# A change to a kernel

A Trainium2 kernel in raw Bass. Each change is traced through the code before it is run; then its result is given, and at the end why.

## The inputs

From the reference program:

~~~python
kernel_name = 'mk_flamingo_gated_d2_seqx_r8_1e4a97'
~~~

The reference program's inputs, by name, type and shape:

~~~text
x: float32 [16, 256, 128]
ctx_1024: float32 [16, 64, 128]
mask_BxS2_if1: int32 [16, 64]
mask_BxS2_ik0: int32 [16, 64]
g_xattn: float32 [2]
g_ffn: float32 [2]
L0_xattn_Wq: float32 [128, 128]
L0_xattn_Wk: float32 [128, 128]
L0_xattn_Wv: float32 [128, 128]
L0_xattn_Wo: float32 [128, 128]
L0_ffn_wqkv: float32 [2, 128, 1536]
L0_ffn_q_scale: float32 [2, 64]
L0_ffn_k_scale: float32 [2, 64]
L0_ffn_wo: float32 [2, 512, 128]
L0_ffn_ln_g: float32 [2, 128]
L0_ffn_ln_b: float32 [2, 128]
L0_ffn_w1: float32 [2, 128, 682]
L0_ffn_b1: float32 [2, 682]
L0_ffn_w2: float32 [2, 341, 128]
L0_ffn_b2: float32 [2, 128]
L1_xattn_Wq: float32 [128, 128]
L1_xattn_bq: float32 [128]
L1_xattn_Wk: float32 [128, 128]
L1_xattn_bk: float32 [128]
L1_xattn_Wv: float32 [128, 128]
L1_xattn_bv: float32 [128]
L1_xattn_Wfc: float32 [128, 128]
L1_xattn_bfc: float32 [128]
L1_ffn_router_w: float32 [8, 128]
L1_ffn_w1: float32 [128, 1536]
L1_ffn_w2: float32 [1536, 128]
~~~

## The kernel

This version passes the check below. Parts that the changes do not touch are left out, as marked.

~~~python
from contextlib import ExitStack
import numpy as np
import concourse.bass as bass
from concourse import mybir
F32 = mybir.dt.float32
F32R = mybir.dt.float32r
BF16 = mybir.dt.bfloat16
I32 = mybir.dt.int32
U32 = mybir.dt.uint32
ALU = mybir.AluOpType
ACT = mybir.ActivationFunctionType
AX_X = mybir.AxisListType.X
P = 128
D = 128
B, S, SC = 16, 256, 64
T = B * S // P
UPS = S // P
XH, XD = 16, 8
XP = XH // 2
HALF = D // 2
LH, LD, WIN = 8, 64, 64
LP = LH // 2
INNER = LH * LD
QK_SCALE = 8
ROOT_SHIFT = 16
NORM_FLOOR = 1e-24
HID = 341
HCH = [128, 128, 85]
EW = [128] * 4 + [256] * 4
# ... lines 30 to 35 stand in the diff
def position_tables():
    f = np.float32
    half = np.arange(0, LD, 2, dtype=f)
    inv = f(1.0) / np.power(f(10000.0), half / f(LD))
    t = np.arange(S, dtype=f)
    fr = t[:, None] * inv[None, :]
    fr = np.concatenate([fr, fr], -1)
    base = (half + f(0.4 * LD)) / f(1.4 * LD)
    power = (t - f(S // 2)) / f(WIN // 2)
    sc = np.power(base[None, :], power[:, None])
    sc = np.concatenate([sc, sc], -1).astype(f)
    cos, sin = np.cos(fr).astype(f), np.sin(fr).astype(f)
    sgn = np.concatenate([-np.ones(LD // 2, f), np.ones(LD // 2, f)])
    up = f(2.0 ** (ROOT_SHIFT // 2))
    c = np.stack([cos * sc * f(QK_SCALE), cos / sc], 1) * up
    s = np.stack([sin * sc * sgn * f(QK_SCALE), sin / sc * sgn], 1) * up
    lay = lambda a: a.reshape(UPS, P, 2, LD).transpose(1, 0, 2, 3).reshape(P, -1).astype(f)
    return lay(c), lay(s)
def constants():
# ... lines 55 to 64 left out
    half = (p[:, None] // SC == np.arange(2)[None, :]).astype(f)
# ... lines 66 to 82 left out
def after(eng, sem, count):
    if count > 0:
        eng.wait_ge(sem, count)
def settle(eng, totals):
    for sem, count in totals:
        eng.wait_ge(sem, count)
class Shared:
# ... lines 90 to 97 left out
        self.ident = c32[:, 0:P]
# ... lines 99 to 119 left out
        self.kT = [sb(f"kT{l}", 2 * B * SC, F32R) for l in range(2)]
        self.vall = [sb(f"vall{l}", B * D) for l in range(2)]
# ... lines 122 to 127 left out
        self.mw1, self.mw2 = sb("mw1", 2 * HID), sb("mw2", 3 * D)
        self.vec = sb("vec", 8)
# ... lines 130 to 132 left out
    def sem(self, name):
        return self.ctx.enter_context(self.nc.semaphore(name))
# ... lines 135 to 138 left out
def load_twice(eng, dst, src, signal):
    for e in range(2):
        eng.dma_start(dst.rearrange("p (i e c) -> p i e c", i=2, e=2)[:, :, e, :], src.rearrange("p (i c) -> p i c", i=2))\
            .then_inc(signal, 16)
def load_bias_twice(eng, dst, src, signal):
    for e in range(2):
        for i in range(2):
            eng.dma_start(dst[HALF * e:HALF * e + HALF, i:i + 1], col(src[HALF * i:HALF * i + HALF])).then_inc(signal, 16)
class Phase:
    def __init__(self, g, name):
        self.g, self.name = g, name
        self.mem, self.taken = ExitStack(), [{}, {}]
    def sb(self, label, cols, dt=F32, rows=P):
        return self.mem.enter_context(self.g.nc.sbuf_tensor(f"{self.name}_{label}", [rows, cols], dt))
    def many(self, label, n, cols, dt=F32):
        return [self.sb(f"{label}{i}", cols, dt) for i in range(n)]
    def bank(self, label, at, n=1):
        with ExitStack() as mem:
            if at:
                mem.enter_context(self.g.nc.psum_tensor(f"{self.name}_{label}_below", [P, 512 * at], F32))
            return mem.enter_context(self.g.nc.psum_tensor(f"{self.name}_{label}", [P, 512 * n], F32))
    def take(self, pe, l, label):
        for sem, count in self.taken[l][label]:
            pe.wait_ge(sem, count)
    def close(self):
        self.mem.close()
def load_attention_weights(eng, g, l, part):
    a, (i, j) = g.a, divmod(part - 2, 3)
    if part == 0:
        src, dst = a["L0_ffn_wqkv"][l], g.wqkv[:, :]
    elif part == 1:
        src, dst = a["L0_ffn_wo"][l].rearrange("(c p) d -> p c d", p=P), g.lwo[:, :].rearrange("p (c d) -> p c d", d=D)
    else:
        v, lo = a[("L0_ffn_q_scale", "L0_ffn_k_scale")[i]][l], (LD * i, 2 * LD + LD * i, 2 * LD + LD * i + LD // 2)[j]
        of = (slice(0, LD), slice(LD // 2, LD), slice(0, LD // 2))[j]
        src, dst = v[of].partition_broadcast(P), g.scl[:, lo:lo + of.stop - of.start]
    eng.dma_start(dst, src).then_inc(g.s_aw, 16)
def load_mlp_weights(sp, g, l):
    a, bias = g.a, g.a["L0_ffn_b1"][l]
    sp.dma_start(g.mw1[:, :], a["L0_ffn_w1"][l]).then_inc(g.s_mw, 16)
    sp.dma_start(g.vec[:, 0:1], col(a["L0_ffn_ln_g"][l])).then_inc(g.s_mw, 16)
    sp.dma_start(g.vec[:, 1:2], col(a["L0_ffn_ln_b"][l])).then_inc(g.s_mw, 16)
    for c, k in enumerate(HCH):
        sp.dma_start(g.mw2[0:k, D * c:D * c + D], a["L0_ffn_w2"][l][P * c:P * c + k, :]).then_inc(g.s_mw, 16)
        sp.dma_start(g.vec[0:k, 2 + c:3 + c], col(bias[P * c:P * c + k])).then_inc(g.s_mw, 16)
        sp.dma_start(g.vec[0:k, 5 + c:6 + c], col(bias[HID + P * c:HID + P * c + k])).then_inc(g.s_mw, 16)
    sp.dma_start(g.mw2[HCH[2]:HCH[2] + 1, 2 * D:3 * D], a["L0_ffn_b2"][l].rearrange("(o d) -> o d", o=1)).then_inc(g.s_mw, 16)
# ... lines 186 to 191 left out
class Norm:
    def __init__(self, g, name):
        self.g = g
        self.s_st, self.s_rs, self.s_nm = (g.sem(f"{name}_{i}") for i in ("stats", "rstd", "norm"))
    def stats(self, v, k, t, src):
        after(v, self.s_nm, k - 1)
        v.bn_stats(t[:, 0:6], src).then_inc(self.s_st, 1)
        v.wait_ge(self.s_st, 2 * k + 1)
        v.bn_aggr(t[:, 6:8], t[:, 0:6]).then_inc(self.s_st, 1)
# ... lines 201 to 209 left out
class Setup(Phase):
# ... lines 211 to 225 left out
        self.ps_a, self.ps_b, self.ps_c = self.bank("ps_a", 0, 2), self.bank("ps_b", 2, 2), self.bank("ps_c", 6, 2)
# ... lines 227 to 234 left out
    def load_x(self, sp, i):
        lo, hi = self.x_parts[i:i + 2]
# ... lines 237 to 306 left out
    def copy_k(self, act, l, i):
        act.wait_ge(self.s_k, 2 * l + i + 1)
        act.activation(self.g.kT[l][:, B * SC * i:B * SC * i + B * SC], self.ps_k[l][i][:, :], ACT.Identity,
                       bias=self.g.bk[:, i:i + 1] if l else 0.0).then_inc(self.s_ks, 1)
# ... lines 311 to 374 left out
    def gpsimd(self, p, l, s):
# ... lines 376 to 380 left out
        c, wait = divmod(s - 2 * T - 8, 3)
        if 0 <= c < 8 and not wait:
            at, keys = slice(512 * (c % 4), 512 * (c % 4) + 512), slice(512 * (c % 2), 512 * (c % 2) + 512)
# ... lines 384 to 395 left out
LAG = 8
class Cross(Phase):
# ... lines 398 to 406 left out
        self.h, self.hT = self.many("h", 2, D), self.many("hT", 2, D)
# ... lines 408 to 411 left out
        self.st, self.stat = self.many("st", 4, 32), self.many("stat", 2, 2 * XH)
        self.banks = []
# ... lines 414 to 423 left out
    def tensor(self, pe, l, s):
        g = self.g
        ps_s, ps_t, ps_x, ps_q, ps_o, ps_w = self.banks[l]
        n = s - 3
        if 0 <= n < T:
# ... lines 429 to 439 left out
            rows = HALF + 1 if l or n % 2 else P
            for i in range(2):
                dst, at, half = ps_s[:, 512 * i:512 * i + 512], slice(512 * i, 512 * i + 512), slice(P * i, P * i + P)
# ... lines 443 to 513 left out
    def scalar(self, act, l, s):
        g = self.g
        _, ps_t, ps_x, ps_q, ps_o, ps_w = self.banks[l]
# ... lines 517 to 574 left out
    def vector(self, v, l, s):
        g = self.g
        ps_s, _, _, ps_q, ps_o, ps_w = self.banks[l]
# ... lines 578 to 640 left out
        if 0 <= n < T:
# ... lines 642 to 644 left out
            up = slice(0, HALF)
# ... lines 646 to 653 left out
    def roots(self, p, l, n):
        t, lo, hi = self.st[n % 4], 0 if n < T else 1, 2 if not l and n >= LAG else 1
        k = self.rooted(l, n) - 3
        both = t[:, 12:16].rearrange("p (a b) -> p a b", b=2)
# ... lines 658 to 663 left out
        p.tensor_scalar(t[:, 16 + lo:16 + hi], both[:, lo:hi, 1], 1e-5, None, ALU.add).then_inc(self.s_rs, 1)
# ... lines 665 to 671 left out
    def gpsimd(self, p, l, s):
        g = self.g
        if s == -3:
            for t in self.vpair:
                p.memset(t[:, :], 0.0).then_inc(self.s_z, 1)
            p.wait_ge(self.s_z, 4 if l else 2)
            if l:
                for t in self.vpair:
                    p.tensor_copy(t[:, :].rearrange("p (r c) -> p r c", c=32)[:, :, 16:18],
                                  g.halves.unsqueeze(1).broadcast_to([P, XP, 2])).then_inc(self.s_z, 1)
                p.wait_ge(self.s_z, 6)
# ... lines 683 to 685 left out
        if l and s == -3:
            p.wait_ge(self.setup.s_wo[1], 32)
            p.wait_ge(self.setup.s_tanh, 1)
            p.tensor_scalar(g.bfc[:, :], g.bfc[:, :], g.tg[:, 1:2], None, ALU.mult).then_inc(self.s_xb, 1)
        n = s - 4
        if l and 0 <= n < T:
            p.wait_ge(self.s_xb, n + 1)
            p.wait_ge(self.s_hn, T + n + 1)
            p.tensor_tensor(tok(g.x, n), tok(g.x, n), g.bfc[:, :], ALU.add).then_inc(self.s_xb, 1)
        n = s - 3
        if 0 <= n < T and n % 2 == 0:
# ... lines 697 to 702 left out
            for i in range(2):
# ... lines 704 to 706 left out
                dst = self.vpair[b % 2][SC * i:SC * i + SC, :].rearrange("p (r c) -> p r c", c=32)
                p.tensor_copy(dst[:, :, XD * i:XD * i + XD], src).then_inc(self.s_vb, 1)
            p.wait_ge(self.s_vb, base + 2)
            if not l:
                p.tensor_tensor(self.vpair[b % 2][:, :].rearrange("p (r c) -> p r c", c=32)[:, :, 16:18],
                                g.halves.unsqueeze(1).broadcast_to([P, XP, 2]),
                                g.maskc[:, b:b + 1].unsqueeze(2).broadcast_to([P, XP, 2]), ALU.mult).then_inc(self.s_vb, 1)
        n = s - 1
        if 0 <= n < T:
            k, b = T * l + n, n // 2
            blk, keys, own, rows = ((self.khm, g.kTm, g.own_pad, HALF + 1), (self.khl, g.kT[l], g.own, P))[n % 2]
# ... lines 718 to 735 left out
def load_shifted(sp, h, s_d, src, n, k):
    r = n % UNROLL
    sp.dma_start(h[r][:, 0:64], src[:, D * n:D * n + 64]).then_inc(s_d[r], 16)
    sp.dma_start(h[r][1:P, 64:D], src[0:P - 1, D * n + 64:D * n + D]).then_inc(s_d[r], 16)
    if n % 2:
        sp.dma_start(h[r][0:1, 64:D], src[P - 1:P, D * n - 64:D * n]).then_inc(s_d[r], 16)
def landed(k):
    return (48 if k % 2 else 32) * (k // UNROLL + 1)
class Local(Phase):
    def __init__(self, g):
        super().__init__(g, "a")
        self.mem = g.ctx
        self.s_tab, self.s_z, self.s_h, self.s_hc, self.s_vc, self.s_t, self.s_kc, self.s_s, self.s_en, self.s_et, self.s_o, \
            self.s_oc, self.s_y, self.s_yc, self.s_qk, self.s_v, self.s_sq, self.s_r, self.s_ss, self.s_n, self.s_hr, \
            self.s_wh, self.s_wr, self.s_nq, self.s_qc, self.s_mx, self.s_e, self.s_ec, self.s_rt = (g.sem(f"a_{i}") for i in (
                "tab", "z", "h", "hc", "vc", "t", "kc", "s", "en", "et", "o", "oc", "y", "yc", "qk", "v", "sq", "r", "ss", "n",
                "hr", "wh", "wr", "nq", "qc", "mx", "e", "ec", "rt"))
        self.s_d, self.s_vx = [g.sem(f"a_d{i}") for i in range(UNROLL)], [g.sem(f"a_vx{i}") for i in range(4)]
# ... lines 754 to 756 left out
        self.hT, self.hTr = self.many("hT", UNROLL, D, F32R), self.many("hTr", UNROLL, D, F32R)
# ... lines 758 to 760 left out
        self.stat = self.many("stat", UNROLL, 64)
        self.banks = []
        for l, (qk, t, a, b, s) in enumerate(((0, 2, 4, 5, 6), (6, 2, 0, 1, 4))):
            self.banks.append([self.bank(f"ps_qk{l}", qk, 2), self.bank(f"ps_t{l}", t, 2), self.bank(f"ps_a{l}", a),
                               self.bank(f"ps_b{l}", b), self.bank(f"ps_s{l}", s, 2)])
    def late(self):
        self.mem = ExitStack()
        self.qT = self.many("qT", 2, LP * P)
        self.kTr = self.many("kTr", 2, LP * S)
        self.vt, self.vx = self.many("vt", UNROLL, INNER), self.many("vx", 2, INNER)
        self.e, self.eT = self.many("e", 2, LP * 2 * P), self.many("eT", 2, LP * 2 * P)
        self.oT = self.many("oT", 2, INNER)
    def sync(self, sp, l, s):
        if s == -2 and not l:
            sp.wait_ge(self.s_z, 2)
        n = s + 2
        if 0 <= n < T:
            k = T * l + n
            if l:
                sp.wait_ge(self.mlp.s_yc, n + 1)
            else:
                sp.wait_ge(self.cross.s_yn, n + 1)
            after(sp, self.s_h, k - UNROLL + 1)
            load_shifted(sp, self.h, self.s_d, self.g.y, n, k)
        n = s - 4
        if 0 <= n < T:
            k, u, b = T * l + n, n % 2, n // 2
            rows = slice(0, WIN) if u else slice(WIN, P)
            sp.wait_ge(self.s_vc, k + 1)
            after(sp, self.s_o, k - 2 - u)
# ... lines 791 to 797 stand in the diff
    def project_h(self, pe, dst, n, lo):
        h, hr = self.hT[n % UNROLL], self.hTr[n % UNROLL]
        pe.matmul(dst, h[:, :], self.wqh[:, lo:lo + 512], start=True, stop=False)
        pe.matmul(dst, h[:, :], self.wqr[:, lo:lo + 512], start=False, stop=False)
        return pe.matmul(dst, hr[:, :], self.wqh[:, lo:lo + 512], start=False, stop=True)
    def scores(self, pe, ps_s, pair, e, x, u, b):
        rows, at = slice(LD * e, LD * e + LD), P * (LP * e + pair)
        ky = self.kTr[b % 2][rows, S * pair:S * pair + S].rearrange("p (w k) -> p w k", k=WIN)
        own, other = local_keys(2 * u + x)
        if other is None:
            ky = ky[:, own:own + 1, :].broadcast_to([LD, 2, WIN])
        elif other < own:
            ky = ky[:, other:own + 1, :][:, ::-1, :]
        else:
            ky = ky[:, own:other + 1, :]
        dst = ps_s[WIN * x:WIN * x + WIN, at:at + P].rearrange("p (w k) -> p w k", k=WIN)
        return pe.matmul(dst, self.qT[u][rows, P * pair + WIN * x:P * pair + WIN * x + WIN], ky, start=False, stop=(pair == LP - 1))
    def tensor(self, pe, l, s):
        g = self.g
        ps_qk, ps_t, ps_a, ps_b, ps_s = self.banks[l]
        end = T * l + T
        if s == 0:
            if not l:
                settle(pe, self.setup.totals())
            pe.wait_ge(self.s_wh, l + 1)
# ... lines 823 to 832 left out
        if 0 <= n < T:
# ... lines 834 to 836 left out
            pe.wait_ge(self.s_hc, min(k + 7, end))
# ... lines 838 to 841 left out
            m.then_inc(self.s_y, 1)
# ... lines 843 to 861 left out
        if 0 <= n < T:
            k = T * l + n
            pe.wait_ge(self.s_hc, k + 1)
# ... lines 865 to 871 left out
        if 0 <= n < T:
# ... lines 873 to 882 left out
            m.then_inc(self.s_t, 1)
        n = s
        if 0 <= n < T:
            k = T * l + n
            pe.wait_ge(self.s_d[n % UNROLL], landed(k))
# ... lines 888 to 892 left out
            pe.transpose(ps_a[:, 0:P], self.h[n % UNROLL][:, :], g.ident).then_inc(self.s_h, 1)
# ... lines 894 to 925 left out
    def scalar(self, act, l, s):
        g = self.g
        ps_qk, ps_t, ps_a, ps_b, ps_s = self.banks[l]
        if s == -3:
# ... lines 930 to 932 left out
            act.activation(self.wqh[:, :], g.wqkv[:, :], ACT.Copy).then_inc(self.s_wh, 1)
        n = s - 4
        if 0 <= n < T:
# ... lines 936 to 938 left out
            act.activation(self.vt[n % UNROLL][:, :], ps_b[:, :], ACT.Copy).then_inc(self.s_vc, 1)
        n = s - 2
        if 0 <= n < T:
# ... lines 942 to 945 left out
            act.activation(t[:, 32:48], t[:, 32:48], ACT.Relu, bias=g.floor_down).then_inc(self.s_rt, 1)
# ... lines 947 to 958 left out
        if 0 <= n < T:
            k, u, b = T * l + n, n % 2, n // 2
            act.wait_ge(self.s_t, k + 1)
            after(act, self.s_s, k - 2)
            act.activation(self.kTr[b % 2][:, :].rearrange("p (r t) -> p r t", t=S)[:, :, P * u:P * u + P],
                           ps_t[:, 512:1024].rearrange("p (r t) -> p r t", t=P), ACT.Copy).then_inc(self.s_kc, 1)
        n = s - 2
        if 0 <= n < T:
            k, t = T * l + n, self.stat[n % UNROLL]
            act.wait_ge(self.s_rt, 3 * k + 2)
            act.activation(t[:, 48:64], t[:, 32:48], ACT.Exp, scale=-0.5).then_inc(self.s_rt, 1)
        n = s
        if 0 <= n < T:
# ... lines 972 to 974 left out
            act.activation(self.hT[n % UNROLL][:, :], ps_a[:, 0:P], ACT.Copy).then_inc(self.s_hc, 1)
        n = s - 4
        if 0 <= n < T:
# ... lines 978 to 980 left out
            for i in range(2 * LP):
                e, pair = divmod(i, LP)
                root = 48 + 2 * pair + e
                act.activation(self.e[n % 2][:, P * i:P * i + P], ps_s[:, P * i:P * i + P], ACT.Exp, bias=stat[:, 24 + i:25 + i],
                               scale=stat[:, root:root + 1], accum_out=stat[:, 8 + i:9 + i]).then_inc(self.s_e, 1)
# ... lines 986 to 992 left out
        if 0 <= n < T:
# ... lines 994 to 996 left out
            act.activation(self.eT[n % 2][:, :], ps_t[:, :], ACT.Copy).then_inc(self.s_ec, 1)
    def rotate(self, v, ps_qk, n, k, i):
        nt, at, u = UPS * 2 * LD, slice(INNER * i, INNER * i + INNER), n % 2
        qk, out1, out2 = (t[:, at].rearrange("p (h d) -> p h d", d=LD) for t in (ps_qk, self.rot[u], self.rot2))
        lo = 2 * LD * u + LD * i
        cos_, sin_ = self.rtab[:, lo:lo + LD], self.rtab[:, nt + lo:nt + lo + LD]
        v.tensor_tensor(out1, qk, cos_.unsqueeze(1).broadcast_to([P, LH, LD]), ALU.mult).then_inc(self.s_r, 1)
# ... lines 1004 to 1007 left out
    def vector(self, v, l, s):
        g = self.g
        ps_qk, ps_t, ps_a, ps_b, ps_s = self.banks[l]
        nt = UPS * 2 * LD
        if s == -3:
# ... lines 1013 to 1015 left out
            for u in range(UPS):
                for i, src in enumerate((g.cos_t, g.sin_t)):
                    w = 2 * LD
                    v.tensor_tensor(self.rtab[:, nt * i + w * u:nt * i + w * u + w], src[:, w * u:w * u + w],
                                    g.scl[:, w * i:w * i + w], ALU.mult).then_inc(self.s_tab, 1)
            v.wait_ge(self.s_tab, 4 * (l + 1))
        if s == -2:
            v.wait_ge(self.s_wh, l + 1)
            v.tensor_tensor(self.wqr[:, :], g.wqkv[:, :], self.wqh[:, :], ALU.subtract).then_inc(self.s_wr, 1)
# ... lines 1025 to 1030 left out
        if 0 <= n < T:
            v.wait_ge(self.s_y, T * l + n + 1)
            v.tensor_tensor(tok(g.y, n), ps_a[:, 0:D], tok(g.y, n), ALU.add).then_inc(self.s_yc, 1)
# ... lines 1034 to 1041 left out
        if 0 <= n < T:
# ... lines 1043 to 1049 left out
            v.tensor_tensor(stat[:, 24:32].rearrange("p (e r) -> p e r", e=2), stat[:, 0:8].rearrange("p (e r) -> p e r", e=2),
                            stat[:, 48:56].rearrange("p (r e) -> p e r", e=2), ALU.mult).then_inc(self.s_mx, 1)
        n = s - 3
        if 0 <= n < T:
            k = T * l + n
            v.wait_ge(self.s_t, k + 1)
# ... lines 1056 to 1071 left out
        if 0 <= n < T:
            k, r = T * l + n, n % UNROLL
            v.wait_ge(self.s_hc, k + 1)
            after(v, self.s_v, k - UNROLL + 1)
            v.tensor_tensor(self.hTr[r][:, :], ps_a[:, 0:P], self.hT[r][:, :], ALU.subtract).then_inc(self.s_hr, 1)
# ... lines 1077 to 1083 left out
    def clear(self, p):
        for t in self.h[::UPS]:
            p.memset(t[0:1, 64:D], 0.0).then_inc(self.s_z, 1)
        p.wait_ge(self.s_z, 2)
    def gpsimd(self, p, l, s):
        g = self.g
        if s == -3 and not l:
            settle(p, self.setup.totals())
            self.clear(p)
            self.mlp.clear(p)
        n = s - 2
        if 0 <= n < T:
            k, r = T * l + n, self.rot[n % 2][:, 0:INNER]
            p.wait_ge(self.s_r, 4 * k + 2)
            p.tensor_tensor(r, r, self.rot2[:, 0:INNER], ALU.add).then_inc(self.s_nq, 1)
        n = s - 5
        if 0 <= n < T:
            k = T * l + n
            p.wait_ge(self.s_mx, 3 * k + 3)
            e3 = self.e[n % 2][:, :].rearrange("p (r k) -> p r k", k=P)
            p.tensor_tensor(e3, e3, self.stat[n % UNROLL][:, 16:24].unsqueeze(2).broadcast_to([P, 8, P]), ALU.mult)\
                .then_inc(self.s_en, 1)
        n = s - 2
        if 0 <= n < T:
            k, r = T * l + n, self.rot[n % 2][:, INNER:]
            p.wait_ge(self.s_r, 4 * k + 4)
            p.tensor_tensor(r, r, self.rot2[:, INNER:], ALU.add).then_inc(self.s_n, 1)
        n = s - 2
        if 0 <= n < T:
            k, t = T * l + n, self.stat[n % UNROLL]
            p.wait_ge(self.s_n, 2 * k + 1)
            p.wait_ge(self.s_rt, 3 * k + 3)
            r = self.rot[n % 2][:, INNER:].rearrange("p (h d) -> p h d", d=LD)
            p.tensor_tensor(r, r, t[:, 56:64].unsqueeze(2).broadcast_to([P, LH, LD]), ALU.mult).then_inc(self.s_n, 1)
class Mlp(Phase):
# ... lines 1119 to 1135 stand in the diff
        n = s
        if 0 <= n < T:
            k = T * l + n
# ... lines 1139 to 1192 stand in the diff
            act.wait_ge(self.local.s_tab, 4)
# ... lines 1194 to 1213 stand in the diff
                act.wait_ge(self.local.s_yc, 2 * T)
            self.experts.rounded(act, s - 12)
# ... lines 1216 to 1234 stand in the diff
            self.ln.norm(v, T * l + n, self.st[n % 2], self.hn[n % 2][:, :], self.h[n % UNROLL][:, :])
        n = s - 9
        if l and 0 <= n < T:
# ... lines 1238 to 1243 stand in the diff
            if l:
# ... lines 1245 to 1263 stand in the diff
        if l and 13 <= s < 17:
            self.experts.low(p, s - 13)
class Experts(Phase):
    def __init__(self, g):
        super().__init__(g, "m")
        self.s_wh, self.s_wl, self.s_t, self.s_hc, self.s_hf, self.s_hl, self.s_r, self.s_p, self.s_y, self.s_up, self.s_h, \
            self.s_re, self.s_sq, self.s_top, self.s_comb, self.s_yw, self.s_out = (g.sem(f"m_{i}") for i in (
                "wh", "wl", "t", "hc", "hf", "hl", "r", "p", "y", "up", "h", "re", "sq", "top", "comb", "yw", "out"))
        self.ln = Norm(g, "m_ln")
        self.w1h, self.w1l = self.sb("w1h", CH * P, F32R), self.sb("w1l", CH * P, F32R)
        self.h, self.st = self.many("h", 5, D), self.many("st", 2, 16)
        keys = g.kT[0]
        self.hTh, self.hTl = [keys[:, 0:512], keys[:, 512:1024]], [keys[:, 1024:1536], keys[:, 1536:2048]]
        self.hT = self.sb("hT", 512)
        self.probs, self.ri = self.sb("rt", 8 * 64), self.many("ri", 2, E, U32)
        own = self.sb("up", CH * 512)
        self.up = [[(g.y if c < 8 else g.vall[0])[:, 512 * (c % 8):512 * (c % 8) + 512] for c in range(CH)],
                   [own[:, 512 * c:512 * c + 512] for c in range(CH)]]
        self.yw, self.ys = self.sb("yw", E * D), self.many("ys", 2, D)
        self.ps_h = [self.bank(f"ps_h{i}", at) for i, at in enumerate((4, 5, 0))]
        self.ps_y, self.ps_x, self.ps_r = self.bank("ps_y", 2, 2), self.bank("ps_x", 6), self.bank("ps_r", 7)
        self.ps_z = self.bank("ps_z", 4, 2)
    def results(self, n):
        return self.ps_z if n > T - 4 and n % 2 else self.ps_y
    def rt(self, n):
        return self.probs[:, 64 * (n % 8):64 * (n % 8) + 64]
    def sync(self, sp, l, s):
        g = self.g
        n = s - 8
        if 0 <= n < T:
            sp.wait_ge(self.s_up, n + 1)
# ... lines 1295 to 1297 left out
    def rounded(self, act, i):
        at = slice(CH * P // 4 * i, CH * P // 4 * i + CH * P // 4)
        if i == 0:
            act.wait_ge(self.g.s_ew, 48)
        act.activation(self.w1h[:, at], self.g.w1[:, at], ACT.Copy).then_inc(self.s_wh, 1)
    def low(self, p, i):
        at = slice(CH * P // 4 * i, CH * P // 4 * i + CH * P // 4)
        p.wait_ge(self.s_wh, i + 1)
        p.tensor_tensor(self.w1l[:, at], self.g.w1[:, at], self.w1h[:, at], ALU.subtract).then_inc(self.s_wl, 1)
    def tensor(self, pe, l, s):
        g = self.g
        b, r = divmod(s - 2, 4)
        if 0 <= b < T // 4 and r == 0:
# ... lines 1311 to 1314 left out
            for u in range(4):
                n = 4 * b + u
                pe.wait_ge(self.ln.s_nm, n + 1)
                pe.transpose(self.ps_x[:, P * u:P * u + P], self.h[n % 5][:, :], g.ident).then_inc(self.s_t, 1)
# ... lines 1319 to 1329 left out
        if 0 <= b < T // 4:
            if r == 0:
                pe.wait_ge(self.s_hc, b + 1)
                pe.wait_ge(self.s_hl, b + 1)
                if b == 0:
                    pe.wait_ge(self.s_wh, 4)
                    pe.wait_ge(self.s_wl, 4)
                    self.take(pe, l, "h")
            for i in range(3):
# ... lines 1339 to 1343 left out
                pe.matmul(self.ps_h[i][:, :], self.w1l[:, at], self.hTh[b % 2], start=False, stop=True).then_inc(self.s_h, 1)
        n = s - 7
        if 0 <= n < T:
# ... lines 1347 to 1357 left out
            m.then_inc(self.s_y, 1)
    def scalar(self, act, l, s):
        g = self.g
        b, r = divmod(s - 2, 4)
        if 0 <= b < T // 4 and r == 0:
            act.wait_ge(self.s_t, 4 * b + 4)
            after(act, self.s_h, CH * (b - 1))
            act.activation(self.hTh[b % 2], self.ps_x[:, :], ACT.Copy).then_inc(self.s_hc, 1)
            after(act, self.s_r, b)
            after(act, self.s_hl, b)
            act.activation(self.hT[:, :], self.ps_x[:, :], ACT.Copy).then_inc(self.s_hf, 1)
# ... lines 1369 to 1375 left out
        if 0 <= b < T // 4:
            if r == 0:
                after(act, self.s_y, 4 * (b - 1))
            for i in range(3):
                c = 3 * r + i
                act.wait_ge(self.s_h, CH * b + c + 1)
                act.activation(self.up[b % 2][c], self.ps_h[i][:, :], ACT.Relu).then_inc(self.s_re, 1)
            for i in range(3):
                c = 3 * r + i
                act.wait_ge(self.s_re, CH * b + c + 1)
                act.activation(self.up[b % 2][c], self.up[b % 2][c], ACT.Square).then_inc(self.s_sq, 1)
    def vector(self, v, l, s):
# ... lines 1388 to 1391 left out
        if later:
            v.wait_ge(self.s_comb, 4 * n + 4)
            v.wait_ge(self.s_y, n + 1)
            v.tensor_tensor(self.yw[:, :].rearrange("p (e d) -> p e d", d=D),
                            self.results(n)[:, :].rearrange("p (e d) -> p e d", d=D),
                            rt[:, 40:48].unsqueeze(2).broadcast_to([P, E, D]), ALU.mult).then_inc(self.s_yw, 1)
# ... lines 1398 to 1402 left out
        if 0 <= m < T:
            v.wait_ge(self.cross.s_up, T + m + 1)
# ... lines 1405 to 1418 left out
        if top:
            v.wait_ge(self.s_top, 6 * i + 3)
            v.tensor_tensor(t[:, 18:19], t[:, 8:9], t[:, 9:10], ALU.add).then_inc(self.s_top, 1)
        if later:
            v.wait_ge(self.s_yw, 2 * n + 2)
            v.scalar_tensor_tensor(out=tok(g.x, n), in0=self.ys[n % 2][:, :], scalar=g.tg[:, 3:4], in1=tok(g.x, n),
                                   op0=ALU.mult, op1=ALU.add).then_inc(self.s_up, 1)
        if top:
            v.wait_ge(self.s_top, 6 * i + 4)
            v.tensor_scalar(t[:, 18:19], t[:, 18:19], 1e-20, None, ALU.add).then_inc(self.s_top, 1)
# ... lines 1429 to 1431 left out
        if 0 <= b < T // 4 and r == 0:
            v.wait_ge(self.s_hf, b + 1)
            after(v, self.s_h, CH * (b - 1))
            v.tensor_tensor(self.hTl[b % 2], self.hT[:, :], self.hTh[b % 2], ALU.subtract).then_inc(self.s_hl, 1)
    def gpsimd(self, p, l, s):
        g = self.g
        m = s + 3
        if 0 <= m < T:
            self.ln.rstd(p, m, self.st[m % 2])
        n = s - 5
        if 0 <= n < T:
            t = self.rt(n)
            p.wait_ge(self.s_top, 6 * n + 6)
            p.tensor_scalar(t[:, 20:22], t[:, 8:10], t[:, 19:20], None, ALU.mult).then_inc(self.s_comb, 1)
            p.wait_ge(self.s_comb, 4 * n + 1)
            p.tensor_scalar(t[:, 24:32], g.iota, t[:, 16:17], t[:, 20:21], ALU.is_equal, ALU.mult).then_inc(self.s_comb, 1)
            p.wait_ge(self.s_comb, 4 * n + 2)
            p.tensor_scalar(t[:, 32:40], g.iota, t[:, 17:18], t[:, 21:22], ALU.is_equal, ALU.mult).then_inc(self.s_comb, 1)
            p.wait_ge(self.s_comb, 4 * n + 3)
            p.tensor_tensor(t[:, 40:48], t[:, 24:32], t[:, 32:40], ALU.add).then_inc(self.s_comb, 1)
def build(nc, a, out):
    with ExitStack() as ctx:
        g = Shared(nc, a, out, ctx)
        setup = Setup(g)
        setup.close()
        experts = Experts(g)
        experts.close()
        local, mlp = Local(g), Mlp(g)
        local.late()
        local.close()
# ... lines 1462 to 1468 stand in the diff
                          "b": [(cross.s_qc, T), (cross.s_qr, T)],
                          "s": [(cross.s_oc, T), (cross.s_on, 2 * T), (cross.s_nc, T), (cross.s_up, T)]}
        for l in range(2):
            k = T * (l + 1)
# ... lines 1473 to 1481 stand in the diff
        stages, start = [], 0
        for stage, l, later in ((setup, 0, 0), (cross, 0, 0), (local, 0, T + 3), (mlp, 0, T), (local, 1, T + 4), (mlp, 1, T),
                                (cross, 1, T + 3), (experts, 0, T + 3)):
            start += later
            stages.append((stage, l, start))
        steps = range(-3, start + T + 9)
        def turn(step):
            live = [x for x in stages if x[2] - 15 <= step]
            for j in (0, 3, 5):
                if stages[j + 2][2] - 3 <= step < stages[j + 2][2] + 8:
                    return live
            return reversed(stages)
        block = ctx.enter_context(nc.Block())
        @block.sync
        def _(sp):
            for step in steps:
                for stage, l, start in turn(step):
                    stage.sync(sp, l, step - start)
        @block.tensor
        def _(pe):
# ... lines 1502 to 1505 left out
        def _(act):
# ... lines 1507 to 1511 left out
        def _(v):
# ... lines 1513 to 1516 left out
        def _(p):
# ... lines 1518 to 1544 left out
~~~

## The check

Each version is built for the chip and then run in the instruction-level simulator with its race detector on. The run must end, and the outputs must be finite and agree with the reference within bounds. A version can fail by a data race, a semaphore race, a deadlock, NaN or inf, wrong values, a read of memory that it has not written, or a refusal by the build. The simulator fills memory that was never written with NaN and refuses most reads of bytes that still belong to an earlier tile.

## Change 1, to the kernel above

~~~diff
--- before.py
+++ after.py
@@ -30,6 +30,7 @@
 E = len(EW)
 CH = sum(EW) // P
 UNROLL = 4
+PREP = -6
 AWAY = -2.0e38
 LOCAL_AWAY = -1.0e24
 PADDED = -1.0e38
@@ -791,7 +792,7 @@
             sp.dma_start(self.vx[b % 2][rows, :], self.vt[n % UNROLL][rows, :]).then_inc(self.s_vx[2 * (b % 2) + u], 16)
         if s == 16 and l:
             sp.wait_ge(self.mlp.s_y, T)
-            sp.wait_ge(self.mlp.s_ac, 3 * T)
+            sp.wait_ge(self.mlp.s_ac, 3 * T // 2)
             load_mlp_weights(sp, self.g, 1)
         if s == 20 and l:
             load_expert_weights(sp, self.g)
@@ -1119,17 +1120,22 @@
     def __init__(self, g):
         super().__init__(g, "f")
         self.mem = g.ctx
-        self.s_z, self.s_t, self.s_hc, self.s_g, self.s_a, self.s_y, self.s_yc, self.s_gl, self.s_ac, self.s_up = (
-            g.sem(f"f_{i}") for i in ("z", "t", "hc", "g", "a", "y", "yc", "gl", "ac", "up"))
+        self.s_z, self.s_t, self.s_hc, self.s_hl, self.s_g, self.s_a, self.s_y, self.s_yc, self.s_gl, self.s_ac, self.s_up, \
+            self.s_wh, self.s_wl, self.s_bp, self.s_bf = (g.sem(f"f_{i}") for i in (
+                "z", "t", "hc", "hl", "g", "a", "y", "yc", "gl", "ac", "up", "wh", "wl", "bp", "bf"))
         self.s_d = [g.sem(f"f_d{i}") for i in range(UNROLL)]
         self.ln = Norm(g, "f_ln")
-        self.h, self.hn, self.hT = self.many("h", UNROLL, D), self.many("hn", 2, D), self.many("hT", 2, D)
+        self.h, self.hn = self.many("h", UNROLL, D), self.many("hn", 2, D)
+        keys, values = g.kT[0], g.vall[0]
+        self.w1h, self.w1l = keys[:, 0:6 * P], keys[:, 6 * P:12 * P]
+        self.hTh, self.hTl = [keys[:, 12 * P + S * i:12 * P + S * i + S] for i in range(2)], self.many("hTl", 2, S, F32R)
         self.st = self.many("st", 2, 16)
-        self.gl, self.act, self.yo = self.many("gl", 2, 3 * P), self.many("act", 2, 3 * P), self.many("yo", 2, D)
+        self.gl, self.yo = self.many("gl", 2, 3 * S), self.many("yo", 2, D)
+        self.act = [values[:, 3 * S * i:3 * S * i + 3 * S] for i in range(2)]
         self.banks = []
         for l, (x, g, a, y) in enumerate(((0, 6, 2, 4), (6, 4, 2, 0))):
-            self.banks.append([[self.bank(f"{label}{l}_{i}", at + i) for i in range(2)]
-                               for label, at in (("ps_x", x), ("ps_g", g), ("ps_a", a), ("ps_y", y))])
+            pair = lambda label, at: [self.bank(f"{label}{l}_{i}", at + i) for i in range(2)]
+            self.banks.append([pair("ps_x", x), self.bank(f"ps_g{l}", g, 2), self.bank(f"ps_a{l}", a, 2), pair("ps_y", y)])
     def sync(self, sp, l, s):
         if s == 0 and not l:
             sp.wait_ge(self.s_z, 2)
@@ -1139,54 +1145,74 @@
             sp.wait_ge(self.local.s_yc, k + 1)
             after(sp, self.ln.s_nm, k - UNROLL + 1)
             load_shifted(sp, self.h, self.s_d, self.g.y, n, k)
+    def product(self, pe, dst, c, b, signal):
+        at = slice(P * c, P * c + P)
+        pe.matmul(dst, self.w1h[:, at], self.hTh[b % 2][:, :], start=True, stop=False)
+        pe.matmul(dst, self.w1l[:, at], self.hTh[b % 2][:, :], start=False, stop=False)
+        pe.matmul(dst, self.w1h[:, at], self.hTl[b % 2][:, :], start=False, stop=True).then_inc(signal, 1)
     def tensor(self, pe, l, s):
         g = self.g
         ps_x, ps_g, ps_a, ps_y = self.banks[l]
-        if s == 0:
+        if s == 3:
             pe.wait_ge(g.s_mw, g.n_mw * (l + 1))
+            self.take(pe, l, "x")
+            for i, lo in enumerate((0, HID)):
+                for c, w in enumerate(HCH):
+                    m = pe.matmul(ps_x[1][0:w, S + 3 * i + c:S + 3 * i + c + 1], g.mw1[:, lo + P * c:lo + P * c + w], g.vec[:, 1:2],
+                                  start=True, stop=True)
+            m.then_inc(self.s_bp, 1)
         n = s - 4
         if 0 <= n < T:
-            k, u = T * l + n, n % 2
+            k, u, b = T * l + n, n % 2, n // 2
             pe.wait_ge(self.ln.s_nm, k + 1)
-            after(pe, self.s_hc, k - 1)
-            if n == 0:
-                self.take(pe, l, "x")
-            pe.transpose(ps_x[u][:, 0:P], self.hn[u][:, :], g.ident).then_inc(self.s_t, 1)
-        n = s - 7
-        if 0 <= n < T:
-            k, u = T * l + n, n % 2
-            pe.wait_ge(self.s_ac, 3 * k + 3)
+            after(pe, self.s_hc, T // 2 * l + b - 1)
+            after(pe, self.s_hl, T // 2 * l + b - 1)
+            if n == 2:
+                pe.wait_ge(self.s_bf, 2 * l + 2)
+            pe.transpose(ps_x[b % 2][:, P * u:P * u + P], self.hn[u][:, :], g.ident).then_inc(self.s_t, 1)
+        n = s - 5
+        if 0 <= n < T and n % 2:
+            b, q = n // 2, T // 2 * l + n // 2
+            pe.wait_ge(self.s_hc, q + 1)
+            pe.wait_ge(self.s_hl, q + 1)
+            after(pe, self.s_gl, 3 * q)
+            if b == 0:
+                pe.wait_ge(self.s_wh, 2 * l + 2)
+                pe.wait_ge(self.s_wl, 2 * l + 2)
+                pe.wait_ge(self.s_z, 8)
+                self.take(pe, l, "g")
+            for c in range(3):
+                self.product(pe, ps_g[:, S * c:S * c + S], c, b, self.s_g)
+        n = s - 6
+        if 0 <= n < T and n % 2:
+            b, q = n // 2, T // 2 * l + n // 2
+            after(pe, self.s_ac, 3 * q)
+            if b == 0:
+                self.take(pe, l, "a")
+            for c in range(3):
+                self.product(pe, ps_a[:, S * c:S * c + S], 3 + c, b, self.s_a)
+        n = s - 8
+        if 0 <= n < T:
+            k, u, b = T * l + n, n % 2, n // 2
+            pe.wait_ge(self.s_ac, 3 * (T // 2 * l + b) + 3)
             after(pe, self.s_yc, k - 1)
             if n == 0:
                 self.take(pe, l, "y")
             for c, w in enumerate(HCH):
                 w += c == 2
-                m = pe.matmul(ps_y[u][:, 0:D], self.act[u][0:w, P * c:P * c + P], g.mw2[0:w, D * c:D * c + D],
+                at = S * c + P * u
+                m = pe.matmul(ps_y[u][:, 0:D], self.act[b % 2][0:w, at:at + P], g.mw2[0:w, D * c:D * c + D],
                               start=(c == 0), stop=(c == 2))
             m.then_inc(self.s_y, 1)
-        n = s - 5
-        if 0 <= n < T:
-            k, u = T * l + n, n % 2
-            pe.wait_ge(self.s_hc, k + 1)
-            after(pe, self.s_gl, 3 * (k - 1))
-            if n == 0:
-                self.take(pe, l, "g")
-            for c, w in enumerate(HCH):
-                m = pe.matmul(ps_g[u][0:w, P * c:P * c + P], g.mw1[:, HID + P * c:HID + P * c + w], self.hT[u][:, :],
-                              start=True, stop=True)
-            m.then_inc(self.s_g, 1)
-            after(pe, self.s_ac, 3 * (k - 1))
-            if n == 0:
-                self.take(pe, l, "a")
-            for c, w in enumerate(HCH):
-                m = pe.matmul(ps_a[u][0:w, P * c:P * c + P], g.mw1[:, P * c:P * c + w], self.hT[u][:, :],
-                              start=True, stop=True)
-            m.then_inc(self.s_a, 1)
     def scalar(self, act, l, s):
         g = self.g
         ps_x, ps_g, ps_a, ps_y = self.banks[l]
-        if s == 0:
+        if s == PREP:
             act.wait_ge(g.s_mw, g.n_mw * (l + 1))
+            act.wait_ge(self.cross.s_up, T)
+            after(act, self.s_a, 3 * T // 2 * l)
+            act.activation(self.w1h[:, 0:HID], g.mw1[:, HID:2 * HID], ACT.Copy).then_inc(self.s_wh, 1)
+            act.activation(self.w1h[:, 3 * P:3 * P + HID], g.mw1[:, 0:HID], ACT.Copy).then_inc(self.s_wh, 1)
         if s == 14 and not l:
             act.wait_ge(self.local.s_y, T)
             act.wait_ge(self.local.s_wr, 1)
@@ -1194,20 +1220,20 @@
         if 14 <= s < 22 and not l:
             load_attention_weights(act, g, 1, s - 14)
         n = s - 4
-        if 0 <= n < T:
-            k, u = T * l + n, n % 2
+        if 0 <= n < T and n % 2:
+            k, b, q = T * l + n, n // 2, T // 2 * l + n // 2
             act.wait_ge(self.s_t, k + 1)
-            after(act, self.s_g, k - 1)
-            after(act, self.s_a, k - 1)
-            act.activation(self.hT[u][:, :], ps_x[u][:, 0:P], ACT.Identity, bias=g.vec[:, 1:2], scale=g.vec[:, 0:1])\
-                .then_inc(self.s_hc, 1)
+            after(act, self.s_a, 3 * (q - 1))
+            act.activation(self.hTh[b % 2][:, :], ps_x[b % 2][:, 0:S], ACT.Copy, scale=g.vec[:, 0:1]).then_inc(self.s_hc, 1)
         n = s - 5
-        if 0 <= n < T:
-            k, u = T * l + n, n % 2
-            act.wait_ge(self.s_g, k + 1)
-            after(act, self.s_ac, 3 * (k - 1))
+        if 0 <= n < T and n % 2:
+            b, q = n // 2, T // 2 * l + n // 2
+            after(act, self.s_ac, 3 * (q - 1))
+            if b == 0:
+                act.wait_ge(self.s_bf, 2 * l + 2)
             for c, w in enumerate(HCH):
-                act.activation(self.gl[u][0:w, P * c:P * c + P], ps_g[u][0:w, P * c:P * c + P], ACT.Gelu,
+                act.wait_ge(self.s_g, 3 * q + max(c, 1) + 1)
+                act.activation(self.gl[b % 2][0:w, S * c:S * c + S], ps_g[0:w, S * c:S * c + S], ACT.Gelu,
                                bias=g.vec[0:w, 5 + c:6 + c]).then_inc(self.s_gl, 1)
         if l and 12 <= s < 16:
             if s == 12:
@@ -1216,19 +1242,32 @@
     def vector(self, v, l, s):
         g = self.g
         ps_x, ps_g, ps_a, ps_y = self.banks[l]
-        if s == 0:
+        if s == 3:
             v.wait_ge(g.s_mw, g.n_mw * (l + 1))
-            v.wait_ge(self.s_z, 4)
+            v.wait_ge(self.s_z, 8)
+            v.wait_ge(self.s_bp, l + 1)
+            bias = g.vec[:, 2:8].rearrange("p (i c) -> p i c", c=3)
+            more = ps_x[1][:, S:S + 6].rearrange("p (i c) -> p i c", c=3)
+            for rows, c in ((slice(0, P), slice(0, 2)), (slice(0, HCH[2]), slice(2, 3))):
+                v.tensor_tensor(bias[rows, :, c], more[rows, :, c], bias[rows, :, c], ALU.add).then_inc(self.s_bf, 1)
+            v.wait_ge(self.s_bf, 2 * l + 2)
+        n = s - 4
+        if 0 <= n < T and n % 2:
+            b, q = n // 2, T // 2 * l + n // 2
+            v.wait_ge(self.s_hc, q + 1)
+            after(v, self.s_a, 3 * (q - 1))
+            v.scalar_tensor_tensor(out=self.hTl[b % 2][:, :], in0=ps_x[b % 2][:, 0:S], scalar=g.vec[:, 0:1], in1=self.hTh[b % 2][:, :],
+                                   op0=ALU.mult, op1=ALU.subtract).then_inc(self.s_hl, 1)
         n = s - 6
-        if 0 <= n < T:
-            k, u = T * l + n, n % 2
-            v.wait_ge(self.s_gl, 3 * k + 3)
-            v.wait_ge(self.s_a, k + 1)
-            after(v, self.s_y, k - 1)
+        if 0 <= n < T and n % 2:
+            b, q = n // 2, T // 2 * l + n // 2
+            after(v, self.s_y, 2 * (q - 1))
             for c, w in enumerate(HCH):
-                at = slice(P * c, P * c + P)
-                v.scalar_tensor_tensor(out=self.act[u][0:w, at], in0=ps_a[u][0:w, at], scalar=g.vec[0:w, 2 + c:3 + c],
-                                       in1=self.gl[u][0:w, at], op0=ALU.add, op1=ALU.mult).then_inc(self.s_ac, 1)
+                at = slice(S * c, S * c + S)
+                v.wait_ge(self.s_gl, 3 * q + c + 1)
+                v.wait_ge(self.s_a, 3 * q + max(c, 1) + 1)
+                v.scalar_tensor_tensor(out=self.act[b % 2][0:w, at], in0=ps_a[0:w, at], scalar=g.vec[0:w, 2 + c:3 + c],
+                                       in1=self.gl[b % 2][0:w, at], op0=ALU.add, op1=ALU.mult).then_inc(self.s_ac, 1)
         n = s - 3
         if 0 <= n < T:
             after(v, self.s_t, T * l + n - 1)
@@ -1238,6 +1277,11 @@
             v.wait_ge(self.s_yc, T + n + 1)
             v.scalar_tensor_tensor(out=tok(g.x, n), in0=self.yo[n % 2][:, :], scalar=g.tg[:, 2:3], in1=tok(g.x, n),
                                    op0=ALU.mult, op1=ALU.add).then_inc(self.s_up, 1)
+        n = s - 2
+        if 0 <= n < T:
+            k = T * l + n
+            v.wait_ge(self.s_d[n % UNROLL], landed(k))
+            self.ln.stats(v, k, self.st[n % 2], self.h[n % UNROLL][:, :])
         n = s - 8
         if 0 <= n < T:
             v.wait_ge(self.s_y, T * l + n + 1)
@@ -1245,19 +1289,25 @@
                 after(v, self.s_up, n - 1)
             dst = self.yo[n % 2][:, :] if l else tok(g.y, n)
             v.tensor_tensor(dst, ps_y[n % 2][:, 0:D], tok(g.y, n), ALU.add).then_inc(self.s_yc, 1)
-        n = s - 2
-        if 0 <= n < T:
-            k = T * l + n
-            v.wait_ge(self.s_d[n % UNROLL], landed(k))
-            self.ln.stats(v, k, self.st[n % 2], self.h[n % UNROLL][:, :])
     def clear(self, p):
         for t in self.h[::UPS]:
             p.memset(t[0:1, 64:D], 0.0).then_inc(self.s_z, 1)
-        p.wait_ge(self.s_z, 2)
+    def pads(self, p):
+        p.wait_ge(self.cross.s_up, T)
         for t in self.act:
-            p.memset(t[64:P, 2 * P:3 * P], 1.0).then_inc(self.s_z, 1)
-        p.wait_ge(self.s_z, 4)
+            p.memset(t[:, 2 * S:3 * S], 1.0).then_inc(self.s_z, 1)
+        for t in (self.w1h, self.w1l):
+            for i in range(2):
+                p.memset(t[:, 3 * P * i + HID:3 * P * i + 3 * P].bitcast(F32), 0.0).then_inc(self.s_z, 1)
     def gpsimd(self, p, l, s):
+        if s == PREP:
+            if not l:
+                self.pads(p)
+            after(p, self.s_a, 3 * T // 2 * l)
+            for i, (at, lo) in enumerate(((0, HID), (3 * P, 0))):
+                p.wait_ge(self.s_wh, 2 * l + i + 1)
+                p.tensor_tensor(self.w1l[:, at:at + HID], self.g.mw1[:, lo:lo + HID], self.w1h[:, at:at + HID], ALU.subtract)\
+                    .then_inc(self.s_wl, 1)
         n = s - 2
         if 0 <= n < T:
             self.ln.rstd(p, T * l + n, self.st[n % 2])
@@ -1462,7 +1512,7 @@
         cross = Cross(g)
         cross.close()
         cross.setup = local.setup = setup
-        cross.mlp, local.cross, local.mlp, mlp.local, mlp.experts, experts.cross = mlp, cross, mlp, local, experts, cross
+        cross.mlp, local.cross, local.mlp, mlp.local, mlp.experts, mlp.cross, experts.cross = mlp, cross, mlp, local, experts, cross, cross
         cross.taken[0] = {"x": [], "q": [], "s": [(setup.s_ve, 4)], "t": [(setup.s_v1, 2)],
                           "o": [(setup.s_v1, 3)], "w": [(setup.s_v1, 4)]}
         local.taken[0] = {"a": [(cross.s_hc, T)], "qk": [(cross.s_sm, 2 * T)], "t": [(cross.s_tc, T)],
@@ -1473,9 +1523,12 @@
             mlp.taken[l] = {"x": [(local.s_sq, 2 * k), (local.s_r, 4 * k)], "g": [(local.s_e, 8 * k)],
                             "a": [(local.s_ec, k), (local.s_qc, k), (local.s_kc, k)],
                             "y": [(local.s_yc, k), (local.s_oc, k), (local.s_vc, k)]}
-        local.taken[1] = {"qk": [(mlp.s_gl, 3 * T)], "a": [(mlp.s_hc, T)], "b": [(mlp.s_hc, T)], "t": [(mlp.s_ac, 3 * T)],
+        half = T // 2
+        local.taken[1] = {"qk": [(mlp.s_gl, 3 * half)], "a": [(mlp.s_hc, half), (mlp.s_hl, half)],
+                          "b": [(mlp.s_hc, half), (mlp.s_hl, half), (mlp.s_bf, 2)], "t": [(mlp.s_ac, 3 * half)],
                           "s": [(mlp.s_yc, T)]}
-        cross.taken[1] = {"x": [(mlp.s_hc, 2 * T)], "q": [(mlp.s_hc, 2 * T)], "s": [(mlp.s_gl, 6 * T)], "t": [(mlp.s_ac, 6 * T)],
+        cross.taken[1] = {"x": [(mlp.s_hc, T), (mlp.s_hl, T)], "q": [(mlp.s_hc, T), (mlp.s_hl, T), (mlp.s_bf, 4)],
+                          "s": [(mlp.s_gl, 3 * T)], "t": [(mlp.s_ac, 3 * T)],
                           "o": [(mlp.s_yc, 2 * T)], "w": [(mlp.s_yc, 2 * T)]}
         experts.taken[0] = {"x": [(cross.s_hc, 2 * T)], "r": [(cross.s_qc, 2 * T), (cross.s_qr, 2 * T)],
                             "h": [(cross.s_sm, 4 * T), (cross.s_oc, 2 * T), (cross.s_on, 4 * T)], "y": [(cross.s_tc, 2 * T)]}
~~~

### Trace

1. The diff, hunk by hunk:
- `PREP = -6` is new.
- Local's sync waits `s_ac` for `3 * T // 2`.
- Mlp's constructor has new semaphores. `w1h`, `w1l`, `hTh` are made as views of `g.kT[0]`, and `act` moves into `g.vall[0]`. `hTl` is new, `gl` doubles, `ps_g` and `ps_a` become two-bank tensors.
- `tensor`: bias matmuls at s=3, paired transposes, three-term products, y at `s - 8`.
- `scalar` rounds weights at PREP. `hTh` and Gelu go by pairs.
- `vector`: bias add, `hTl`, paired `act`. `stats` moves ahead of yc.
- `clear` loses its two waits, `pads` is new, and gpsimd makes `w1l`.
- `build` gains `mlp.cross` and new `taken` counts.

2. Constants: T=32, S=256, 16 pairs per layer. Starts are cross0 0, local0 35, mlp0 67, local1 103, mlp1 135, cross1 170, experts 205. PREP falls at steps 61 and 129. `turn` admits a stage from start-15, so it is reached in both.

3. Do the borrowed bytes fit? `kT[0]` has 2*16*64=2048 columns: `w1h` 0:768, `w1l` 768:1536, `hTh` 1536:2048. `vall[0]` has 2048, and `act` uses 0:1536. Net growth is 2*256 (hTl) + 768 (gl) - 256 (hT) - 768 (act) = 256 columns, 1 KiB. It can only move Cross's allocation further from Experts' low addresses.

4. Could cross 0 still read `kT[0]` or `vall[0]`? ACT and `pads` both do `wait_ge(self.cross.s_up, T)`. The last token's update follows its attention, hence the gpsimd copies it used. Cross 1 takes `g.kT[l]` with l=1.

5. Unwritten bytes? `HID`=341, so rounding fills 0:341 and 384:725. The pads zero 341:384 and 725:768 of both halves. PE waits `s_wh` 2, `s_wl` 2, `s_z` 8; increments are 2 (clear) + 2 + 4 = 8. `act` row 85, which meets the b2 row of `mw2`, is set to 1.0 over all partitions; vector writes only rows 0:85 of it, after `s_z` 8. Nothing overwrites those ones before layer 1.

6. The removed `wait_ge(self.s_z, 2)`: can sp's wait for 2 pass on pad increments? All eight come from one gpsimd queue. By the Trainium skill's GPSIMD reference, each core starts the next instruction only after its own share of the previous one, and completion needs all eight cores, so the clear memsets finish first.

7. Bias path. Six one-column matmuls land in `ps_x[1]` columns 256:262. Each has start=True; the skill's PSUM page says this clears bits, not data, so earlier columns remain. Vector waits `s_bp` l+1, adds into `vec` 2:8 with index 2+3i+c, matching the loads (value biases 2:5, gate 5:8). Rows past 85 of c=2 are untouched. The first transpose into that bank, n=2, waits `s_bf`. Gelu's first pair waits it too.

8. Pair 0: transposes at s=4,5 go to `ps_x[0]`; hc and hl at s=5; g products s=6, Gelu s=6; a products s=7, `act` s=7; y for n=0,1 at s=8,9. ACT reads the x bank, then vector waits `s_hc` before reading it, so they do not collide.

9. Banks in the products: c=0 and c=1 share a bank. The c=1 start occurs after c=0 is complete. Readers wait `3 * q + max(c, 1) + 1`, so c=0 is read only after c=1 ends; c=2 is in the other bank. The next pair waits `s_gl` 3q or `s_ac` 3q.

10. Reuse in a middle pair q=5: `hTh[1]` waits `s_a` 12, the end of pair 3. Pair 3's a ran at s=13, and hc of pair 5 is at s=15. `hTl` uses the same count. `gl` waits `s_ac` 12. `act` waits `s_y` 8, tokens 0..7, ending at s=15, before s=17. Transposes wait hc and hl of pair 3. All lie earlier in program order.

11. Same-step cycle? At odd s vector waits hc, which waits PE transposes, which precede PE's a; those need norm from the previous step. y's n=2b comes at 2b+8, after `act` at 2b+7. No circle inside Mlp.

12. Layer turnover. `s_ac` ends at 48, so reload of `mw1`, `mw2`, `vec` follows every use: `act` implies gl and a, a implies hc, hl, `w1l`, and `s_y` T covers `mw2`. Rounding for layer 1 waits the reload and `s_a` 48. gpsimd sees `mw1` through `s_wh` 3 and 4.

13. `taken`: per-layer totals are hc 16, hl 16, gl 48, ac 48, bf 2. The local 1 and cross 1 counts match those and their doubles. Experts' `hTh` and `up` reuse follows cross 1, which waited ac 96 and yc 64.

14. The later y: token 31's y is now at mlp s=39, step 106, where reversed order puts local 1 (s=3) first on PE. If PE took "s" (waiting `s_yc` 32) at local s=3, it would block its own y. The score lines are left out. ACT consumes scores at `n = s - 4`, which fits a first use at s=4, step 107, but does not prove it. Likewise cross 1's "o" would have to be taken after s=4 (step 174); its scores start at `n = s - 3`, and "o" follows exp and transposes. The printed lines show no early take.

15. Moved a products: token 31's pair has a and `act` at s=37, step 104 and step 172. Local's first "t" readers are at `n = s - 3`, step 106. Cross "t" follows scores at step 173. Layer 0's x take at s=3 needs `s_r` 128, issued at local s=33, before step 70.

16. Operands: `hTl` has one PSUM input, `ps_x`, and one SBUF input. gpsimd touches SBUF only. ACT Copy takes a per-partition scale, which the skill's ScalarE page allows as a pointer operand. The zero memset goes through an F32 bitcast of an F32R tensor; the Trainium skill does not say whether a builder check minds that.

17. Values: W(g·hn)+W·b+b1 equals the old expression. The hi·hi, lo·hi, hi·lo terms leave only the tiny lo·lo product.

18. Weighing: no printed line gives a race, stale read or wrong count. The riskiest access is the reuse of `kT[0]` and `vall[0]`, closed by `wait_ge(self.cross.s_up, T)` and `s_z` 8. The residual danger is a hang from the later y against hidden takes, then a build refusal. The forecast is a pass.

Verdict before the run: it passes the check (chance of passing: 71 in 100).

### Result

The version passed the check.

## Why change 1 passed

A near version failed with a data race:

~~~text
PsumBankConflict: PSUM bank conflict (core 0): Activation READ(f_ps_g0) and the earlier PE WRITE(f_ps_g0) both use PSUM bank 6, partitions 0-31, and nothing orders them: the earlier instruction is PE instruction #3029 and engine Activation is only synchronized with PE instructions through #3026.
Prior Instruction I-5577 :  PE Matmult out=[dt.float32@f_ps_g0_set+256:[[1024, 128], [1, 256]]] in=[dt.float32r@f_hTl0_set:[[256, 128], [1, 256]], dt.float32r@kT0_set+128:[[2048, 128], [1, 128]]] start_tensor_calc=False stop_tensor_calc=True tile_size=(128, 128) tile_position=(0, 0)  update:S[f_g]++1
[cut]
~~~

From that version to this one:

~~~diff
--- before.py
+++ after.py
@@ -1233,5 +1233,5 @@
                 act.wait_ge(self.s_bf, 2 * l + 2)
             for c, w in enumerate(HCH):
-                act.wait_ge(self.s_g, 3 * q + c + 1)
+                act.wait_ge(self.s_g, 3 * q + max(c, 1) + 1)
                 act.activation(self.gl[b % 2][0:w, S * c:S * c + S], ps_g[0:w, S * c:S * c + S], ACT.Gelu,
                                bias=g.vec[0:w, 5 + c:6 + c]).then_inc(self.s_gl, 1)
@@ -1266,5 +1266,5 @@
                 at = slice(S * c, S * c + S)
                 v.wait_ge(self.s_gl, 3 * q + c + 1)
-                v.wait_ge(self.s_a, 3 * q + c + 1)
+                v.wait_ge(self.s_a, 3 * q + max(c, 1) + 1)
                 v.scalar_tensor_tensor(out=self.act[b % 2][0:w, at], in0=ps_a[0:w, at], scalar=g.vec[0:w, 2 + c:3 + c],
                                        in1=self.gl[b % 2][0:w, at], op0=ALU.add, op1=ALU.mult).then_inc(self.s_ac, 1)
@@ -1273,10 +1273,15 @@
             after(v, self.s_t, T * l + n - 1)
             self.ln.norm(v, T * l + n, self.st[n % 2], self.hn[n % 2][:, :], self.h[n % UNROLL][:, :])
-        n = s - 10
+        n = s - 9
         if l and 0 <= n < T:
             v.wait_ge(self.s_yc, T + n + 1)
             v.scalar_tensor_tensor(out=tok(g.x, n), in0=self.yo[n % 2][:, :], scalar=g.tg[:, 2:3], in1=tok(g.x, n),
                                    op0=ALU.mult, op1=ALU.add).then_inc(self.s_up, 1)
-        n = s - 9
+        n = s - 2
+        if 0 <= n < T:
+            k = T * l + n
+            v.wait_ge(self.s_d[n % UNROLL], landed(k))
+            self.ln.stats(v, k, self.st[n % 2], self.h[n % UNROLL][:, :])
+        n = s - 8
         if 0 <= n < T:
             v.wait_ge(self.s_y, T * l + n + 1)
@@ -1285,9 +1290,4 @@
             dst = self.yo[n % 2][:, :] if l else tok(g.y, n)
             v.tensor_tensor(dst, ps_y[n % 2][:, 0:D], tok(g.y, n), ALU.add).then_inc(self.s_yc, 1)
-        n = s - 2
-        if 0 <= n < T:
-            k = T * l + n
-            v.wait_ge(self.s_d[n % UNROLL], landed(k))
-            self.ln.stats(v, k, self.st[n % 2], self.h[n % UNROLL][:, :])
     def clear(self, p):
         for t in self.h[::UPS]:
~~~

`product` writes each 128-row chunk into 256 columns, so chunks 0 and 1 of `ps_g` share one 2 KiB bank and chunk 2 has the next; `ps_a` is cut the same way. A wait for chunk 0 alone would let its reader start while PE writes chunk 1 into the same bank. The line that keeps it right is `act.wait_ge(self.s_g, 3 * q + max(c, 1) + 1)`, giving counts 3q+2, 3q+2 and 3q+3.

The near version waited `3 * q + c + 1`, so 3q+1 for chunk 0. Its message shows the pair: an ACT read of `f_ps_g0` in bank 6 against the PE write `f_ps_g0_set+256`, which is chunk 1 and its third matmul (`kT0_set+128`, `stop_tensor_calc=True`). PE was known to ACT only through #3026, three matmuls before #3029.

The second changed wait, on `s_a`, closes the same gap between VectorE and `ps_a`; no run shows it failing alone.

The deciding rule is that two engines may not use one bank and quadrant at once, even at disjoint columns. It comes from the message and from the Trainium skill's PSUM page, where the hardware raises `PSUM_COLLISION`.

The trace in hindsight. The forecast was right. Step 9 decided it: chunks 0 and 1 share a bank and "c=0 is read only after c=1 ends".

Step 2 is false in "`turn` admits a stage from start-15": that filter holds only in steps 32-42, 132-142 and 202-212; at steps 61 and 129 `turn` returns all stages reversed. PREP is reached either way.

Step 4 (Cross's reads of `vall[0]`), step 14 (where the score banks are taken) and step 15 (where `s_r` is raised) rest on left-out lines. The pass settles the hang feared in step 14 and the F32 bitcast doubt in step 16, for the build and simulator only.

To carry over. When matmul results are packed into a multi-bank PSUM tensor and released chunk by chunk, work out each chunk's bank and make a chunk's reader on another engine wait for the last PE write to that bank and quadrant, not merely for its own chunk, unless PE waits for that reader before its later writes there.
